# A change to a kernel

A Trainium2 kernel in raw Bass. Each change is traced through the code before it is run; then its result is given, and at the end why.

## The inputs

From the reference program:

~~~python
kernel_name = 'mk_lm_tower_d2_tok_ids256_r4_230e69'
~~~

The reference program's inputs, by name, type and shape:

~~~text
x: int32 [2, 1024]
L0_tok_W: float32 [50257, 64]
L0_attn_Wq: float32 [64, 64]
L0_attn_Wkv: float32 [128, 64]
L0_attn_Wproj: float32 [64, 64]
L0_attn_bproj: float32 [64]
L0_ffn_ln1_w: float32 [64]
L0_ffn_ln2_w: float32 [64]
L0_ffn_wq: float32 [64, 64]
L0_ffn_wk: float32 [32, 64]
L0_ffn_wv: float32 [32, 64]
L0_ffn_wo: float32 [64, 64]
L0_ffn_router_w: float32 [8, 64]
L0_ffn_w1: float32 [8, 170, 64]
L0_ffn_w2: float32 [8, 64, 170]
L0_ffn_w3: float32 [8, 170, 64]
L1_attn_u_w: float32 [192, 64]
L1_attn_u_b: float32 [192]
L1_attn_v_w: float32 [192, 64]
L1_attn_v_b: float32 [192]
L1_attn_o_w: float32 [64, 192]
L1_attn_o_b: float32 [64]
L1_attn_t_w: float32 [64, 64]
L1_attn_t_b: float32 [64]
L1_attn_pos_w: float32 [8, 1]
L1_attn_pos_b: float32 [8]
L1_attn_rpe_lw: float32 [3, 8, 8]
L1_attn_rpe_lb: float32 [3, 8]
L1_attn_out_w: float32 [192, 8]
L1_attn_out_b: float32 [192]
L1_ffn_weight: float32 [64, 64]
L1_ffn_bias: float32 [64]
~~~

## The kernel

This version passes the check below. Parts that the changes do not touch are left out, as marked.

~~~python
from contextlib import ExitStack
import numpy as np
import concourse.bass as bass
from concourse import mybir
F32 = mybir.dt.float32
F32R = mybir.dt.float32r
BF16 = mybir.dt.bfloat16
I32 = mybir.dt.int32
ALU = mybir.AluOpType
ACT = mybir.ActivationFunctionType
AXX = mybir.AxisListType.X
P = 128
B, N, C = 2, 1024, 64
NT = N // P
H1 = 8
NH, NKV, HD = 4, 2, 16
NE, HID = 8, 170
NPAIR = NE // 2
REM = HID - P
D1 = 192
R = 8
LAYERS = 3
L = N // 2
NB = N // L
NW = 3
WINDOW = {(0, 0): 0, (0, 1): 1, (1, 0): 2, (1, 1): 0}
NU = L // 2 // P
NM = L // P
NK = L // P
CONSTANTS = {n: i + 1 for i, n in enumerate(("geo_zero", "geo_ones", "va1_ones", "va2_zero", "va2_ones", "wst_zero",
# ... lines 31 to 37 stand in the diff
NTERM = 6
Q_SLOTS = ((1, 4, 1), (4, 6, 1), (0, 1, 1))
K_SLOTS = ((0, 5, 2), (1, 6, 4), (3, 4, 1))
MROW = HD * NTERM
KROWS = MROW + 3
TOPK_OFF = float(NE)
E_CUT = 2560
LAG = 4
GSLOTS = LAG + 1
ALL_PAIRS = 4 * NPAIR
DUOS = {(n, n3): None for n in range(ALL_PAIRS) for n3 in range(3)}
DUOS[4, 1], DUOS[5, 1] = 0, 1
# ... lines 50 to 56 stand in the diff
        items += [(i, (hh,), 0, 512, 0) for i in range(4) for hh in heads]
    for i, group in ((0, 4), (1, 2), (2, 1), (3, 1)):
        for a in range(0, len(heads), group):
            items.append((i, heads[a:a + group], c * 512, (i + 1) * P, 1))
# ... lines 61 to 70 stand in the diff
def diagonals_to(step):
    return sum(j >= 4 * COL_UNITS[k][1] for k, j in COL_STEPS[:step + 1])
TOP_LAG = 4
RING = []
for _m in range(len(TOP_UNITS)):
    _items = [("rows", _m, _n) for _n in range(len(ROW_ITEMS[_m]))]
    RING += _items[:TOP_LAG] + ([("top", _m - 1, 0)] if _m else []) + _items[TOP_LAG:]
RING.append(("top", len(TOP_UNITS) - 1, 0))
COLS_FROM = RING.index(("top", 0, 0)) + 8
RING_BANKS = (0, 1, 6)
def ring_per_step(step):
    k = COL_STEPS[step][0]
    if k < 5:
        return 1 if step % 8 == 7 else 2
    return 1
# ... lines 86 to 91 stand in the diff
for _s in range(len(COL_STEPS)):
    ORDER.append(("cols", _s, 0))
    if _s >= PV_LAG and _s % 2 == 0:
        ORDER.append(("pv", (_s - PV_LAG) // 2, 0))
    for _ in range(min(len(_todo), ring_per_step(_s))):
        ORDER.append(_todo.pop(0))
    ORDER += y_items(_s)
ORDER += [("pv", len(COL_STEPS) // 2 - _p, 0) for _p in range(PV_LAG // 2, 0, -1)] + [("y", 1, 0), ("yT", 0, 0), ("o", 0, 0)]
assert not _todo
RING_ORDER = [x for x in ORDER if x[0] not in ("cols", "pv")]
WCOLS = {}
_at = 0
for _n, _w in (("q1", P), ("kv1", 2 * P), ("proj1", P), ("q2", P), ("q2r", P), ("k2", 64), ("k2r", 64), ("v2", 64),
               ("wo2", P), ("v3", 2 * D1), ("u3", 2 * D1), ("o3", 3 * P), ("t3", P), ("w4", P),
               ("bproj", P), ("ub", 2 * D1), ("vb", 2 * D1), ("ob", P), ("tb", P), ("b4", P), ("ln2", P),
               ("ln1", 1), ("mask_c", P), ("mask_k", 16), ("eidx", P), ("enum", P)):
    WCOLS[_n] = (_at, _at + _w)
    _at += _w
WTOT = _at
RCOLS = {}
# ... lines 112 to 124 left out
def spread(v, dim, n):
    v = v.unsqueeze(dim)
    shape = list(v.shape)
    shape[dim] = n
    return v.broadcast_to(shape)
def build(nc, idx, emb, pe, wpack, rpack, epack, ident, bfc, rope, tm, tu, tk, out):
    with ExitStack() as ctx:
        def sb(name, shape, dt=F32):
            return ctx.enter_context(nc.sbuf_tensor(name, shape, dt))
        def sem(name):
            return ctx.enter_context(nc.semaphore(name))
# ... lines 136 to 142 left out
        arena = sb("arena", [P, 2 * NT * N])
        tu_s = sb("tu_s", [P, 2, NU, L])
        tk_s = sb("tk_s", [P, 2, NK, L // 2])
        h = sb("h", [P, NT, B, C])
        xc = sb("xc", [P, NT, B, C])
        sq = sb("sq", [P, NT, B, C])
        x1 = sb("x1", [P, NT, B, C])
        xT = sb("xT", [P, N])
        st = sb("st", [P, 12, NT * B])
        rw = sb("rw", [P, 8, NT * B * NE])
# ... lines 153 to 161 left out
        def EP(piece, name, lo, hi):
            a = ECOLS[name][0]
            return piece[:, a + lo:a + hi]
# ... lines 165 to 168 left out
        def plan(region, *parts):
            at, views = 0, []
            for shape, dt in parts:
                cols = int(np.prod(shape)) // (2 if dt == BF16 else 1)
                v = region[:, at:at + cols]
                at += cols
# ... lines 175 to 180 left out
            assert at <= region.shape[1], (at, region.shape)
            return views
        qst, kst, yT, pt = plan(arena, ([2, B * NH, 512], BF16), ([B * NKV, N], BF16), ([4, 512], F32), ([PT_SLOTS, 2, 512], F32))
        _, _, _, pieces_q0, pieces_k, pieces_q1, e_raw = plan(
            arena, ([B * NH, N], BF16), ([B * NKV, N], BF16), ([4, 512], F32),
            ([NTERM, 512], BF16), ([NTERM, 512], BF16), ([NTERM, 512], BF16), ([NSPLIT], F32))
        pieces_q = (pieces_q0, pieces_q1)
        _, _, rope_s, tm_s = plan(arena, ([B * NH, N], BF16), ([B * NKV, N], BF16), ([2, N], F32), ([2, NM, L], F32))
# ... lines 189 to 191 left out
        zacc = (xc[:].rearrange("p j b c -> p (j b c)"), sq[:].rearrange("p j b c -> p (j b c)"))
        us, vs, osp, prd = plan(arena, ([NT, 384], F32), ([NT, 384], F32), ([NB * NK, 2, 384], F32), ([4, 2, 384], F32))
        _, yT3 = plan(arena, ([NT, 384], F32), ([NT, 3, P], F32))
        gt2 = sb("gt2", [P, P])
        af = sb("af", [P, NK, 2, NW, D1])
        afx = sb("afx", [P, 2, NW, D1])
        cbd = sb("cbd", [P, 144])
        tmp = sb("tmp", [P, N])
        va2 = sb("va2", [P, NT, B, NKV, 32])
# ... lines 201 to 205 left out
        wst = sb("wst", [P, N], BF16)
        with ExitStack() as experts:
            e_hi, e_lo, xs = (experts.enter_context(nc.sbuf_tensor(n, sh, F32R)) for n, sh in (
                ("e_hi", [P, NSPLIT]), ("e_lo", [P, NSPLIT]), ("xs", [P, B, N])))
        share = sb("share", [P, 2 * NSPLIT + B * N])
        pe_s, va1, kf1, qf1, qr, kr_, gt, rh, geo = plan(
            share, ([NT, C], F32), ([NT, 132], F32), ([NT, B, C], F32), ([N], F32), ([N], F32), ([N], F32),
            ([2, L], F32), ([4, 2 * P], F32), ([2, NM, 32], F32))
        kr, krest = kr_[:, 0:512], kr_[:, 512:N]
        veo, y3, ssum = plan(share, ([2, NB, NU, 384], F32), ([2, 384], F32), ([2 * NB, 2, 384], F32))
        ld_idx, ld_pe, ld_rp, ld_id, ld_w, ld_bf, ld_rope, ld_m, ld_e, ld_u, ld_k = (
            sem(n) for n in ("ld_idx", "ld_pe", "ld_rp", "ld_id", "ld_w", "ld_bf", "ld_rope", "ld_m", "ld_e", "ld_u", "ld_k"))
# ... lines 218 to 220 left out
        def S(name):
            if name not in names:
                names[name] = sem(name)
            return names[name]
        def mm(o, l, r, start=True, stop=True, **kw):
            return nc.tensor.matmul(o, l, r, start=start, stop=stop, **kw)
        block = ctx.enter_context(nc.Block())
        @block.sync
        def _(sp):
            sp.dma_start(idx_s[:], idx).then_inc(ld_idx, 16)
            sp.dma_start(rp[:], rpack).then_inc(ld_rp, 16)
            sp.dma_start(idt[:], ident).then_inc(ld_id, 16)
            sp.dma_start(pe_s[:], pe).then_inc(ld_pe, 16)
            sp.dma_start(w[:], wpack).then_inc(ld_w, 16)
            sp.dma_start(rope_s[:], rope).then_inc(ld_rope, 16)
            for c in range(2):
                sp.dma_start(rope_k[64 * c:64 * c + 64], rope[0:64, :, c * 512:(c + 1) * 512]).then_inc(ld_rope, 16)
            sp.dma_start(bfc_s[:], bfc).then_inc(ld_bf, 16)
            sp.wait_ge(gathered[0], 8 * NT * B)
            sp.wait_ge(gathered[1], 8 * NT * B)
            for s in range(2):
                sp.dma_start(tm_s[:, s], tm[s]).then_inc(ld_m, 16)
            sp.dma_start(ew[:], epack[:, NSPLIT:ETOT]).then_inc(ld_e, 16)
            sp.dma_start(e_raw, epack[:, 0:NSPLIT]).then_inc(ld_e, 16)
            for s in range(2):
# ... lines 246 to 274 stand in the diff
                sp.dma_start(qst[MROW:KROWS, c, lo:lo + n], mrow[0:12 * n, m % 2]).then_inc(S("top_rows%d" % (m % 2)), 16)
            for a in range(2):
                sp.wait_ge(S("final"), a + 1)
                sp.dma_start(out[:, a * 512:(a + 1) * 512],
                             sq[:, 4 * a:4 * a + 4].rearrange("p j b c -> p (j b c)")).then_inc(S("stored"), 16)
            sp.wait_ge(S("stored"), 32)
        @block.gpsimd
        def _(pool):
            def step(ins):
                chain[0] += 1
                ins.then_inc(pool_chain, 1)
                pool.wait_ge(pool_chain, chain[0])
            chain = [0]
            pool.wait_ge(ld_idx, 16)
            for j in range(NT):
                for b in range(B):
                    n = j * B + b
                    nc.gpsimd.indirect_dma_start(
                        xc[:, j, b, :], None, emb,
# ... lines 294 to 304 left out
            pool.wait_ge(S("constants"), CONSTANTS["wpc_zero"])
            nc.gpsimd.memset(kst[MROW:KROWS], 1.0).then_inc(S("constants"), 1)
            pool.wait_ge(S("constants"), CONSTANTS["k_ones"])
            for n, (pcs, (first, end, by), value) in enumerate(((pieces_q0, Q_SLOTS[0], 1), (pieces_k, K_SLOTS[0], 2),
                                                                (pieces_q1, Q_SLOTS[0], 5))):
                pool.wait_ge(S("rounded"), value)
                nc.gpsimd.tensor_copy(pcs[:, first + by:end:by], spread(pcs[:, first], 1, 2)).then_inc(S("copies"), 1)
            pool.wait_ge(S("e_split"), 1)
            pool.wait_ge(S("k_pieces"), 1)
            pool.wait_ge(S("q_pieces"), 2)
            nc.gpsimd.tensor_tensor(e_lo[:, 0:E_CUT], e_raw[:, 0:E_CUT], e_hi[:, 0:E_CUT].bitcast(F32),
                                    ALU.subtract).then_inc(S("e_split"), 1)
            pool.wait_ge(S("af_done"), 2 * NK + 2)
            nc.gpsimd.tensor_tensor(e_lo[:, E_CUT:NSPLIT], e_raw[:, E_CUT:NSPLIT], e_hi[:, E_CUT:NSPLIT].bitcast(F32),
                                    ALU.subtract).then_inc(S("e_split"), 1)
            def top_pieces(m):
                _, c, heads = TOP_UNITS[m]
                n = 4 * len(heads)
                x, pcs = rw[:, m, 16:16 + n], mpc[:, m % 2, 0:3 * n].rearrange("p (q x) -> p q x", q=3)
                if c == 0:
                    pool.wait_ge(S("ring_read"), RING_ORDER.index(("rows", m, len(ROW_ITEMS[m]) - 1)) + 1)
                else:
                    pool.wait_ge(S("top_all"), m)
                if m >= 2:
                    pool.wait_ge(S("ring"), RING_ORDER.index(("top", m - 2, 0)) + 1)
                step(nc.gpsimd.tensor_copy(pcs[:, 0], x))
                step(nc.gpsimd.tensor_tensor(x, x, pcs[:, 0], ALU.subtract))
                step(nc.gpsimd.tensor_copy(pcs[:, 1], x))
                nc.gpsimd.tensor_tensor(pcs[:, 2], x, pcs[:, 1], ALU.subtract).then_inc(S("top_pieces"), 1)
            def diagonal(n):
                k, j = COL_STEPS[n]
                c = COL_UNITS[k][1]
                if j < 4 * c:
                    return
                lo = step_from(n)
                behind = P if c == 0 and j == 1 else 0
                v = pt[:, n % PT_SLOTS, :, lo - behind:lo + P]
                pool.wait_ge(S("exp_done"), n + 1)
                nc.gpsimd.affine_select(out=v, in_=v, pattern=[[0, 2], [1, P + behind]], compare_op=ALU.is_ge, fill=0.0,
                                        base=-behind, channel_multiplier=-1).then_inc(S("masked"), 1)
            for kind, x, y in ORDER:
                if kind == "rows" and y == len(ROW_ITEMS[x]) - 1:
                    top_pieces(x)
                elif kind == "cols":
                    diagonal(x)
            for t in range(4):
# ... lines 351 to 362 left out
            for n in range(NB * NK):
                kt, i = n // NB, n % NB
                for o in range(NB):
                    q = NB * n + o
                    pool.wait_ge(S("prd"), 2 * (q + 1))
                    if i == 0:
                        dst = osp[:, o * NK + kt]
# ... lines 370 to 377 left out
        def _(pe):
            def transposes(src, banks, ready, done, values=(1, 2)):
                for j in range(NT):
# ... lines 381 to 384 left out
                    if j % 4 == 3:
                        ins.then_inc(done, 1)
            def projection(x, weights, banks, done):
                for j in range(NT):
# ... lines 389 to 391 left out
                    if j % 4 == 3:
                        ins.then_inc(done, 1)
            def keep_warm(n, bank):
                for _ in range(n):
                    mm(ps[:, bank], ident_b, bfc_s[:, 0:512])
            pe.wait_ge(ld_rp, 16)
            pe.wait_ge(ld_id, 16)
            for i in range(LAYERS + 1):
# ... lines 400 to 404 left out
                if i == LAYERS - 1:
                    pe.wait_ge(ld_bf, 16)
                    keep_warm(7, 7)
# ... lines 408 to 418 left out
            keep_warm(6, 6)
# ... lines 420 to 433 left out
            keep_warm(4, 6)
            transposes(sq, 4, S("attn1"), S("T1b"))
            projection("xT1b", "proj1", 0, S("o1"))
# ... lines 437 to 447 left out
            def transfer(n, bank):
                lhs = gt2[:] if n == 2 * NK else gt[:, 1 - n % 2, n // 2 * P:(n // 2 + 1) * P]
# ... lines 450 to 452 left out
            for n in range(EARLY_AF):
# ... lines 454 to 456 left out
            pe.wait_ge(S("af_done"), EARLY_AF)
            transposes(sq, 2, S("n2"), S("T2"))
            def queries(c, banks):
                pe.wait_ge(S(("xT2_lo", "xT2_hi")[c]), 1)
                for x, name in enumerate(("q2", "q2r")):
# ... lines 462 to 464 left out
            for x, name in enumerate(("k2", "k2r")):
                for c in range(2):
                    ins = mm(ps[64 * c:64 * c + 64, 6 + x], W(name), xT[:, c * 512:(c + 1) * 512],
                             tile_position=(0, 64 * c), skip_group_check=True)
                ins.then_inc(S("qk2"), 1)
            queries(1, 0)
            def late_transfer(n):
                if n == EARLY_AF + 1:
                    pe.wait_ge(S("rope_read"), 2)
                if n >= EARLY_AF + 2:
                    pe.wait_ge(S("af_done"), n - 1)
                transfer(n, (2, 4)[(n - EARLY_AF) % 2])
            for n in range(EARLY_AF, EARLY_AF + 2):
                late_transfer(n)
            pe.wait_ge(S("rope_read"), 4)
            for j in range(NT):
                ins = mm(ps[:, 7, j * 64:(j + 1) * 64], xT[:, j * P:(j + 1) * P], W("v2"))
            ins.then_inc(S("v2"), 1)
            for n in range(EARLY_AF + 2, 2 * NK + 1):
                late_transfer(n)
# ... lines 485 to 491 stand in the diff
                taken[0] += 1
                if n >= len(RING_BANKS):
                    pe.wait_ge(S("ring_read"), n - len(RING_BANKS) + 1)
                return RING_BANKS[n % len(RING_BANKS)]
# ... lines 496 to 504 stand in the diff
                             kst[0:MROW, b * NKV + hh // 2, key0:key0 + wd], start=x == 0, stop=part == 0)
                if part == 1:
                    o = ps[:, bank, 0:len(heads) * wd].rearrange("p (h t) -> p h t", t=wd)[:, :, wd - P:wd]
                    ins = mm(o, ident_b, spread(mask_ts, 1, len(heads)), start=False, stop=True)
                ins.then_inc(S("ring"), 1)
            def top_transpose(m):
                n = 12 * len(TOP_UNITS[m][2])
                pe.wait_ge(S("top_pieces"), m + 1)
                bank = ring_bank()
                mm(ps[0:n, bank, 0:P], mpc[:, m % 2, 0:n], ident_b).then_inc(S("ring"), 1)
            def score_cols(n):
                k, j = COL_STEPS[n]
                b, c, hp = COL_UNITS[k]
                if n == 0:
                    pe.wait_ge(S("af_done"), 2 * NK + 1)
                if n >= 2:
                    pe.wait_ge(S("exp_done"), n - 1)
                m = TOP_OF[k]
                pe.wait_ge(S("top_rows%d" % (m % 2)), 16 * (m // 2 + 1))
                lo, bank = step_from(n), 2 + 2 * (n % 2)
                for x in range(2):
                    ins = mm(ps[:, bank + x, lo:512], kst[0:KROWS, b * NKV + hp, j * P:(j + 1) * P],
                             qst[0:KROWS, c, b * NH + 2 * hp + x, lo:512])
# ... lines 528 to 547 left out
            def y_transposes(b, c):
                k = COL_UNITS.index((b, c, 0))
                if k == 0:
                    pe.wait_ge(ld_e, 32)
# ... lines 552 to 557 left out
            def token_transposes(c):
                for b in range(B):
                    pe.wait_ge(S("ring_read"), RING_ORDER.index(("y", b, c)) + 1)
# ... lines 561 to 564 left out
            def out_projection(c):
                pe.wait_ge(S("ring_read"), RING_ORDER.index(("yT", c, 0)) + 1)
# ... lines 567 to 585 left out
            keep_warm(34, 7)
# ... lines 587 to 594 left out
            pe.wait_ge(S("e_split"), 3)
            pe.wait_ge(S("xs_lo"), B)
            for b in range(B):
                pe.wait_ge(S("xs_hi"), b + 1)
                for j in range(NT):
                    o = ps[:, 6, (j * B + b) * 8:(j * B + b + 1) * 8]
                    mm(o, xs[:, b, j * P:(j + 1) * P], EP(e_hi, "rt", 0, 8), start=True, stop=False)
# ... lines 602 to 605 left out
            def up(t, pr, n3):
# ... lines 607 to 613 left out
                for m, name in enumerate(("w1", "w3")):
# ... lines 615 to 617 left out
                    mm(o, EP(e_hi, name, tile * P, (tile + 1) * P), rhs, start=True, stop=False)
# ... lines 619 to 663 left out
            for n, (t, pr) in enumerate(order):
# ... lines 665 to 677 left out
            keep_warm(22, 6)
            transposes(x1, 2, S("n3"), S("T3"))
            def uv(n):
                tile = n % NT
                at = (tile // 4) * L + (1 - tile // 2 % 2) * (L // 2) + tile % 2 * P
                bank = 4 + n % 4 if n < NT else tile
                mm(ps[:, bank, 0:384], xT[:, at:at + P], W(("v3", "u3")[n // NT])).then_inc(S("uv"), 1)
# ... lines 685 to 693 left out
            for n in range(NB * NK):
# ... lines 695 to 710 left out
            def back_transposes(unit):
                if unit == 0:
                    pe.wait_ge(S("prd"), PRODUCTS * (NB * NK))
# ... lines 714 to 730 left out
            for unit in range(NB * NU):
# ... lines 732 to 736 left out
                for kt in range(NK):
                    pe.wait_ge(S("spectra"), NB * kt + blk + 1)
                    for s in range(2):
                        ins = mm(ps[:, 2 * (unit % 2) + s, 0:384], tk_s[:, s, kt, u * P:(u + 1) * P],
                                 osp[:, blk * NK + kt, s], start=(kt == 0), stop=(kt == NK - 1))
# ... lines 742 to 747 left out
            keep_warm(4, 3)
            transposes(xc, 4, S("d3"), S("T3b"))
            projection("xT3b", "t3", 0, S("t3"))
            keep_warm(46, 7)
# ... lines 752 to 754 left out
        def _(act):
# ... lines 756 to 760 left out
            def evac(bank, done_wait, value, out_sem, scale=None):
                act.wait_ge(done_wait, value)
# ... lines 763 to 766 left out
            def squares(i, src):
                for a in range(2):
                    act.wait_ge(S("centred"), 2 * (i - (i > 2)) + a + 1)
                    nc.scalar.activation(sq[:, 4 * a:4 * a + 4], src[:, 4 * a:4 * a + 4], ACT.Square).then_inc(S("squared"), 1)
            loads = [0]
            def next_function(func):
                nc.scalar.activation(unused[:, loads[0]:loads[0] + 1], idt[0:1, 0:1], func)
                loads[0] += 1
            act.wait_ge(ld_id, 16)
            next_function(ACT.Sqrt)
# ... lines 777 to 785 left out
            squares(0, xc)
            act.wait_ge(S("mean_squares"), NORMS["var1"])
# ... lines 788 to 791 left out
            next_function(ACT.Exp)
            act.wait_ge(S("qmin"), 1)
            nc.scalar.activation(qf1[:], tmp[:], ACT.Exp).then_inc(S("qexp"), 1)
            for a in range(2):
                act.wait_ge(S("kmin"), a + 1)
                nc.scalar.activation(kf1[:, 4 * a:4 * a + 4], kf1[:, 4 * a:4 * a + 4], ACT.Exp).then_inc(S("kexp"), 1)
            for a in range(2):
                act.wait_ge(S("kf1"), a + 1)
                nc.scalar.copy(va1[:, 4 * a:4 * a + 4, 0:P].rearrange("p j (b c) -> p j b c", b=B),
                               ps[:, 2 * a:2 * a + 2].rearrange("p a (g b k c) -> p (a g) b k c", g=2, b=B, k=2)[:, :, :, 1, :]).then_inc(S("va1"), 1)
            next_function(ACT.Sqrt)
            evac(4, S("T1b"), 1, S("xT1b_lo"))
            for s in range(2):
                act.wait_ge(S("gf"), s + 1)
                nc.scalar.copy(gt[:, s], ps[:, 4 + s]).then_inc(S("gt_done"), 1)
            nc.scalar.copy(gt2[:, 1:P], ps[:, 4, 1:P]).then_inc(S("gt_done"), 1)
            act.wait_ge(S("gf"), 3)
            nc.scalar.copy(gt2[:, 0:1], ps[:, 6, 0:1]).then_inc(S("gt_done"), 1)
            def af_copy(n, bank):
                act.wait_ge(S("afp"), n + 1)
# ... lines 812 to 827 stand in the diff
                act.wait_ge(S(("rotated", "rest")[part]), value)
                dst = pcs[:, first:end:by] if part else pcs[:, first]
                nc.scalar.copy(dst, spread(src, 1, 2) if part else src).then_inc(S("rounded"), 1)
            act.wait_ge(S("gf"), 3)
            piece(1, 1, pieces_q0, Q_SLOTS, 0, qr[:, 0:512])
            piece(2, 2, pieces_k, K_SLOTS, 0, kr)
            piece(3, 1, pieces_q0, Q_SLOTS, 1, tmp[:, 0:512])
            piece(4, 2, pieces_k, K_SLOTS, 1, krest)
# ... lines 836 to 857 stand in the diff
                act.wait_ge(S("pv"), UNIT_END[k] // 2)
                if k >= 4:
                    b, c, _ = COL_UNITS[k - 4]
                    act.wait_ge(S("ring"), RING_ORDER.index(("y", b, c)) + 1)
# ... lines 862 to 870 stand in the diff
                    act.wait_ge(S("pv"), (n - PT_SLOTS) // 2 + 1)
                lo, bank = step_from(n), 2 + 2 * (n % 2)
                nc.scalar.activation(pt[:, n % PT_SLOTS, :, lo:512], ps[:, bank:bank + 2, lo:512], ACT.Exp,
                                     scale=HD ** -0.5).then_inc(S("exp_done"), 1)
                if n - 4 in UNIT_END[:-1]:
                    y_copy(UNIT_END.index(n - 4))
            y_copy(len(COL_UNITS) - 2)
            y_copy(len(COL_UNITS) - 1)
            next_function(ACT.Sqrt)
            for a in (1, 0):
                act.wait_ge(S("ring_read"), RING_ORDER.index(("o", a, 0)) + 1)
                nc.scalar.activation(sq[:, 4 * a:4 * a + 4], x1[:, 4 * a:4 * a + 4], ACT.Square).then_inc(S("squared"), 1)
            act.wait_ge(S("mean_squares"), NORMS["var2b"])
            nc.scalar.activation(st[:, 3], st[:, 2], ACT.Sqrt).then_inc(S("roots"), 1)
            next_function(ACT.Exp)
            for b in range(B):
                act.wait_ge(S("Te"), b + 1)
                nc.scalar.copy(xs[:, b, 0:512], ps[:, (0, 4)[b]]).then_inc(S("xs_lo"), 1)
            act.wait_ge(S("lmax"), 1)
            nc.scalar.activation(rw[:, 1], rw[:, 0], ACT.Exp).then_inc(S("lexp"), 1)
            next_function(ACT.Silu)
# ... lines 892 to 908 left out
            next_function(ACT.Sqrt)
            squares(3, xc)
            act.wait_ge(S("mean_squares"), NORMS["var3"])
            nc.scalar.activation(st[:, 3], st[:, 2], ACT.Sqrt).then_inc(S("roots"), 1)
            next_function(ACT.Silu)
# ... lines 914 to 924 left out
            next_function(ACT.Sqrt)
            for unit in range(NB * NU):
# ... lines 927 to 929 left out
                nc.scalar.copy(tmp[:, 0:384], ps[:, 2 * (unit % 2), 0:384]).then_inc(S("inv_even"), 1)
# ... lines 931 to 936 left out
            squares(4, xc)
            act.wait_ge(S("mean_squares"), NORMS["var3b"])
            nc.scalar.activation(st[:, 3], st[:, 2], ACT.Sqrt, scale=1.0 / D1).then_inc(S("roots"), 1)
            next_function(ACT.Silu)
            for a in range(2):
                act.wait_ge(S("e3"), a + 1)
                v = xc[:, 4 * a:4 * a + 4]
                nc.scalar.activation(v, v, ACT.Silu).then_inc(S("xr"), 1)
            next_function(ACT.Sqrt)
            squares(5, xc)
            act.wait_ge(S("mean_squares"), NORMS["var4"])
# ... lines 948 to 950 left out
        def _(dve):
# ... lines 952 to 957 left out
            def evac(bank, done_wait, value, out_sem, scale=None):
                dve.wait_ge(done_wait, value)
                if scale is None:
                    V.tensor_copy(xT[:, 512:N], ps[:, bank]).then_inc(out_sem, 1)
                else:
                    V.tensor_scalar(xT[:, 512:N], ps[:, bank], scale, None, ALU.mult).then_inc(out_sem, 1)
            def per_token(v):
                return spread(v, 2, C)
            def flat3(t):
                return t[:].rearrange("p j b c -> p (j b) c")
            def flat2(t):
                return t[:].rearrange("p j b c -> p (j b c)")
            def half3(t, a):
                return t[:, 4 * a:4 * a + 4].rearrange("p j b c -> p (j b) c")
            def half2(t, a):
                return t[:, 4 * a:4 * a + 4].rearrange("p j b c -> p (j b c)")
            def halfj(t, a):
                return t[:, 4 * a:4 * a + 4].rearrange("p j b c -> p j (b c)")
            def hst(k, a):
                return st[:, k, 8 * a:8 * a + 8]
            def square_sums(i, halves=(0, 1)):
# ... lines 979 to 991 stand in the diff
                for a in range(2):
                    V.tensor_tensor(half3(dst, a), half3(src, a), spread(hst(k, a), 2, C), ALU.mult).then_inc(done, 1)
            def add_bank(t, banks, ready):
                def complete(a):
                    dve.wait_ge(ready, a + 1)
                    step(V.tensor_tensor(half2(t, a), half2(t, a), ps[:, banks + a], ALU.add))
                return complete
            def weigh(n):
                dve.wait_ge(S("wb"), n + 1)
                dve.wait_ge(S("down"), n + 1)
                if n >= 2:
                    dve.wait_ge(S("zsum"), n - 1)
                V.tensor_tensor(zp_[:, n % 2], ps[:, 5 + n % 2], wb[:, n % 2], ALU.mult).then_inc(S("zpair"), 1)
            dve.wait_ge(ld_rp, 16)
            def square(i):
                dve.wait_ge(S("r_h"), i + 1)
                if i >= 1:
                    dve.wait_ge(S("r_ss"), i)
                V.tensor_tensor(rh[:, 1], rh[:, 0], rh[:, 0], ALU.mult).then_inc(S("r_sq"), 1)
# ... lines 1011 to 1021 left out
            def embed(a):
# ... lines 1023 to 1026 left out
                step(V.tensor_tensor(h[:, js], xc[:, js], spread(pe_s[:, js], 2, B), ALU.add))
            centre(0, S("mean_squares"), embed)
# ... lines 1029 to 1031 left out
            scale_rows(sq, xc, 4, S("n1"))
# ... lines 1033 to 1038 left out
            V.tensor_scalar(tmp[:], qps, 0.0, None, ALU.min).then_inc(S("qmin"), 1)
# ... lines 1040 to 1054 left out
                g = slice(8 * a, 8 * a + 8)
                dve.wait_ge(S("kexp"), a + 1)
                V.scalar_tensor_tensor(out=kf3[:, g], in0=kps[:, g], scalar=0.0, in1=kf3[:, g], op0=ALU.max,
                                       op1=ALU.add).then_inc(S("kf1"), 1)
            dve.wait_ge(S("qexp"), 1)
            V.scalar_tensor_tensor(out=qf1[:], in0=qps, scalar=0.0, in1=qf1[:], op0=ALU.max, op1=ALU.add).then_inc(S("qf1"), 1)
            dve.wait_ge(S("ctx1"), 1)
            dve.wait_ge(ld_w, 16)
            V.tensor_tensor(cbd[:, 0:P], ps[:, 6, 0:P], W("mask_c"), ALU.mult).then_inc(S("cbd"), 1)
            V.tensor_scalar(cbd[:, P:144], W("mask_k"), ps[:, 6, P:P + 1], None, ALU.mult).then_inc(S("cbd"), 1)
            nd = ps[:, 0:4].rearrange("p a (g x) -> p (a g) x", g=2)
            den = rw[:, 0].rearrange("p (j g) -> p j g", g=16)
            for a in range(2):
                js = slice(4 * a, 4 * a + 4)
                dve.wait_ge(S("nd1"), a + 1)
                step(V.tensor_scalar(den[:, js], nd[:, js, P:144], 1e-6, None, ALU.max))
                step(V.reciprocal(den[:, js], den[:, js]))
                V.tensor_tensor(sq[:, js].rearrange("p j b (g d) -> p j (b g) d", d=8),
                                nd[:, js, 0:P].rearrange("p j (g d) -> p j g d", d=8),
                                spread(den[:, js], 3, 8), ALU.mult).then_inc(S("attn1"), 1)
# ... lines 1075 to 1081 stand in the diff
            step(V.tensor_tensor(st[:, 5], st[:, 5], st[:, 1], ALU.mult))
            V.tensor_scalar(st[:, 5], st[:, 5], 1.0 / C, 1e-6, ALU.mult, ALU.add).then_inc(S("mean_squares"), 1)
            step(V.tensor_tensor(flat3(x1), flat3(xc), per_token(st[:, 4]), ALU.mult))
            dve.wait_ge(S("roots"), NORMS["rms2"])
            step(V.reciprocal(st[:, 7], st[:, 6]))
            scale_rows(sq, x1, 7, S("n2"))
            evac(3, S("T2"), 2, S("xT2_hi"), scale=W("ln1"))
            dve.wait_ge(ld_rope, 48)
            def turn(n, banks, dst, rest, tables):
                dve.wait_ge(S("qk2"), 2 * n + 1)
                V.tensor_tensor(dst, ps[:, banks], tables[0], ALU.mult).then_inc(S("rope_read"), 1)
                dve.wait_ge(S("qk2"), 2 * n + 2)
                V.tensor_tensor(rest, ps[:, banks + 1], tables[1], ALU.mult).then_inc(S("rope_read"), 1)
                dve.wait_ge(S("rope_read"), 2 * n + 2)
                V.tensor_tensor(dst, dst, rest, ALU.add).then_inc(S("rotated"), 1)
            def rest_of(value, x, pcs, slots, rest):
                dve.wait_ge(S("rounded"), value)
                V.tensor_tensor(rest, x, pcs[:, slots[0][0]], ALU.subtract).then_inc(S("rest"), 1)
            def last_piece(value, pcs, slots, rest, done):
                dve.wait_ge(S("rounded"), value)
                V.tensor_tensor(pcs[:, slots[2][0]], rest, pcs[:, slots[1][0]], ALU.subtract).then_inc(done, 1)
            turn(0, 4, qr[:, 0:512], tmp[:, 0:512], [rope_s[:, x, 0:512] for x in range(2)])
            turn(1, 6, kr, krest, [rope_k[:, x] for x in range(2)])
            rest_of(1, qr[:, 0:512], pieces_q0, Q_SLOTS, tmp[:, 0:512])
            rest_of(2, kr, pieces_k, K_SLOTS, krest)
            last_piece(3, pieces_q0, Q_SLOTS, tmp[:, 0:512], S("q_pieces"))
            last_piece(4, pieces_k, K_SLOTS, krest, S("k_pieces"))
# ... lines 1109 to 1116 stand in the diff
                i, heads, _, wd, part = ROW_ITEMS[m][item]
                at = heads[0] - TOP_UNITS[m][2][0]
                src = ps[:, RING_BANKS[n % 3], 0:len(heads) * wd].rearrange("p (h t) -> p h t", t=wd)
                V.tensor_reduce(top_view(m, part)[:, at:at + len(heads), i], src, AXX, ALU.max, negate=True).then_inc(S("ring_read"), 1)
# ... lines 1121 to 1127 stand in the diff
                                spread(dn, 3, HD), ALU.mult).then_inc(S("ring_read"), 1)
            for n, (kind, x, y) in enumerate(RING_ORDER):
                bank = RING_BANKS[n % 3]
                dve.wait_ge(S("ring"), n + 1)
                if kind == "rows":
                    reduce_rows(n, x, y)
                    if y == len(ROW_ITEMS[x]) - 1 and TOP_UNITS[x][1] == 1:
                        cols = 4 * len(TOP_UNITS[x][2])
                        dve.wait_ge(S("ring_read"), n + 1)
                        V.tensor_tensor(rw[:, x, 16:16 + cols], rw[:, x, 0:cols], rw[:, x, 16:16 + cols],
                                        ALU.min).then_inc(S("top_all"), 1)
                elif kind == "top":
                    rows = 12 * len(TOP_UNITS[x][2])
                    if x >= 2:
                        dve.wait_ge(S("top_rows%d" % (x % 2)), 16 * (x // 2))
                    V.tensor_copy(mrow[0:rows, x % 2], ps[0:rows, bank, 0:P]).then_inc(S("ring_read"), 1)
                elif kind == "y":
                    divide(n, x, y)
                elif kind == "yT":
                    V.tensor_copy(xT[:, x * 512:(x + 1) * 512], ps[:, bank]).then_inc(S("ring_read"), 1)
# ... lines 1148 to 1150 left out
            V.tensor_scalar(st[:, 2], st[:, 1], 1.0 / C, 1e-6, ALU.mult, ALU.add).then_inc(S("mean_squares"), 1)
            dve.wait_ge(S("roots"), NORMS["rms2b"])
            step(V.reciprocal(st[:, 4], st[:, 3]))
            for a in range(2):
                step(V.tensor_tensor(half3(xc, a), half3(x1, a), spread(hst(4, a), 2, C), ALU.mult))
                step(V.tensor_tensor(halfj(xc, a), halfj(xc, a), spread(W("ln2"), 1, 4), ALU.mult))
                hi, lo = (fhl[:, 4 * a:4 * a + 4, :, q, :].rearrange("p j b c -> p (j b) c") for q in range(2))
                V.tensor_copy(hi.bitcast(F32R), half3(xc, a)).then_inc(S("fhl"), 1)
                dve.wait_ge(S("fhl"), 2 * a + 1)
                V.tensor_tensor(lo, half3(xc, a), hi, ALU.subtract).then_inc(S("fhl"), 1)
            for b in range(B):
                dve.wait_ge(S("Te"), 3 + b)
                V.tensor_copy(xs[:, b, 512:N], ps[:, (1, 5)[b]]).then_inc(S("xs_hi"), 1)
            step(V.tensor_tensor(flat2(h), flat2(h), flat2(x1), ALU.add))
            g3 = lambda k: rw[:, k].rearrange("p (g e) -> p g e", e=NE)
# ... lines 1166 to 1208 left out
            w16, r16 = (rw[:, k].rearrange("p (j e) -> p j e", e=B * NE) for k in (7, 0))
# ... lines 1210 to 1223 left out
            centre(3, S("mean_squares"), add_bank(h, 0, S("moe")))
            dve.wait_ge(S("roots"), NORMS["std3"])
            step(V.reciprocal(st[:, 4], st[:, 3]))
            scale_rows(x1, xc, 4, S("n3"))
            dve.wait_ge(S("T3"), 2)
            V.tensor_copy(xT[:, L:L + L // 2], ps[:, 3, 0:L // 2][:, ::-1]).then_inc(S("xT3_hi"), 1)
            V.tensor_copy(xT[:, L + L // 2:N], ps[:, 3, L // 2:L]).then_inc(S("xT3_hi"), 1)
# ... lines 1231 to 1243 left out
            def spectra(kt, o):
                q = NB * (NB * kt + 1) + o
                dve.wait_ge(S("part"), 2 * (q + 1))
                V.tensor_tensor(osp[:, o * NK + kt], osp[:, o * NK + kt], ssum[:, (kt % 2) * NB + o],
                                ALU.add).then_inc(S("spectra"), 1)
            dve.wait_ge(S("af_done"), 2 * NK + 2)
            for n in range(NB * NK):
# ... lines 1251 to 1264 left out
            for o in range(NB):
                spectra(NK - 1, o)
            step(V.tensor_tensor(flat2(h), flat2(h), flat2(x1), ALU.add))
            step(V.tensor_tensor(xc[:].rearrange("p j b c -> p j (b c)"), x1[:].rearrange("p j b c -> p j (b c)"),
                                 spread(W("ob"), 1, NT), ALU.subtract))
            dve.wait_ge(S("uv_silu"), 2 * NT)
            for unit in range(NB * NU):
# ... lines 1272 to 1275 left out
                step(V.tensor_tensor(y3[:, 0], tmp[:, 0:384], odd, ALU.add))
                V.tensor_tensor(y3[:, 1], tmp[:, 0:384], odd, ALU.subtract).then_inc(S("inv_read"), 1)
                dve.wait_ge(S("inv_read"), unit + 1)
                at = 4 * (unit // NU) + unit % NU
                V.tensor_tensor(y3[:, 0], y3[:, 0], us[:, at], ALU.mult).then_inc(S("y3"), 1)
                V.tensor_tensor(y3[:, 1], y3[:, 1], us[:, at + NU], ALU.mult).then_inc(S("y3"), 1)
            for a in range(2):
                dve.wait_ge(S("o3"), a + 1)
                V.tensor_tensor(half2(xc, a), half2(xc, a), ps[:, 6 + a], ALU.subtract).then_inc(S("d3"), 1)
            evac(5, S("T3b"), 2, S("xT3b_hi"))
            for a in range(2):
                dve.wait_ge(S("t3"), a + 1)
                V.tensor_tensor(halfj(xc, a), ps[:, a].rearrange("p (j x) -> p j x", j=4), spread(W("tb"), 1, 4),
                                ALU.add).then_inc(S("centred"), 1)
            square_sums(4)
            V.tensor_copy(st[:, 2], st[:, 1]).then_inc(S("mean_squares"), 1)
# ... lines 1292 to 1294 left out
            scale_rows(xc, xc, 4, S("e3"))
            def add_branch(a):
                dve.wait_ge(S("xr"), a + 1)
                step(V.tensor_tensor(half2(h, a), half2(h, a), half2(xc, a), ALU.add))
            centre(5, S("mean_squares"), add_branch)
            dve.wait_ge(S("roots"), NORMS["std4"])
            step(V.reciprocal(st[:, 4], st[:, 3]))
            scale_rows(sq, xc, 4, S("n4"))
# ... lines 1303 to 1308 left out
def positions():
    pos = np.arange(N, dtype=np.float32)[:, None]
# ... lines 1311 to 1315 left out
def rope_tables():
    inv = (1.0 / 10000.0 ** (np.arange(0, HD, 2, dtype=np.float32) / HD)).astype(np.float32)
    f = np.outer(np.arange(N, dtype=np.float32), inv).astype(np.float32)
# ... lines 1319 to 1322 left out
def fourier_tables():
# ... lines 1324 to 1336 left out
    return (lay(tm, NM), lay(tu, NU), lay(tk, NK),
            alt.reshape(NM, P, 2).transpose(1, 0, 2).reshape(P, -1).astype(np.float32))
def kernel(**inputs):
# ... lines 1340 to 1452 left out
    return np.ascontiguousarray(np.asarray(o).reshape(P, NT, B, C).transpose(2, 1, 0, 3).reshape(B, N, C))
~~~

## The check

Each version is built for the chip and then run in the instruction-level simulator with its race detector on. The run must end, and the outputs must be finite and agree with the reference within bounds. A version can fail by a data race, a semaphore race, a deadlock, NaN or inf, wrong values, a read of memory that it has not written, or a refusal by the build. The simulator fills memory that was never written with NaN and refuses most reads of bytes that still belong to an earlier tile. The race detector takes semaphore waits and drains, with what follows from them, as order. Queue order serves between TensorE's matmuls and transposes, except in the row-tile case below; on another engine it does not order a compute instruction's write after an earlier compute instruction's read, whatever the distance. It also counts as data races, when nothing orders them, two engines on one PSUM bank and 32-partition quadrant, reads included; two matmuls from different row tiles of one tiling mode into one bank and quadrant; and two Pool instructions in which different Q7 cores both read or both write the same 16 partitions, the cores being counted from each operand's start partition. A wait on an engine's compute instruction covers its earlier compute instructions. Most reads of SBUF or PSUM bytes last written under another tensor's name are refused, padding included.

## Change 1, to the kernel above

~~~diff
--- before.py
+++ after.py
@@ -31,7 +31,7 @@
                                              "wpc_zero", "k_ones"))}
 NORMS = {"var1": 1, "var2": 2, "msq2": 3, "var2b": 4, "var3": 5, "var3b": 6, "var4": 7,
          "std1": 1, "std2": 2, "rms2": 3, "rms2b": 4, "std3": 5, "rms3b": 6, "std4": 7}
-EARLY_AF = 7
+EARLY_AF = 5
 PRODUCTS = 2 * NB
 GR = R + 1
 NEG = -1.0e30
@@ -50,7 +50,7 @@
 for _d in range(2, ALL_PAIRS // 2 - 1):
     DUOS[2 * _d + 2, 1] = _d
 DUOS[ALL_PAIRS - 1, 2] = ALL_PAIRS // 2 - 1
-TOP_UNITS = [(0, 0, (0, 1, 2, 3)), (0, 1, (0, 1)), (0, 1, (2, 3)), (1, 1, (0, 1)), (1, 1, (2, 3)), (1, 0, (0, 1, 2, 3))]
+TOP_UNITS = [(0, 0, (0, 1)), (0, 0, (2, 3)), (0, 1, (0, 1)), (0, 1, (2, 3)), (1, 1, (0, 1)), (1, 1, (2, 3)), (1, 0, (0, 1, 2, 3))]
 def row_items(c, heads):
     items = []
     if c == 1:
@@ -61,10 +61,11 @@
     return items
 ROW_ITEMS = [row_items(c, heads) for _, c, heads in TOP_UNITS]
 COL_UNITS = [(0, 0, 0), (0, 0, 1), (0, 1, 0), (0, 1, 1), (1, 1, 0), (1, 1, 1), (1, 0, 0), (1, 0, 1)]
-TOP_OF = [0, 0, 1, 2, 3, 4, 5, 5]
+TOP_OF = [0, 1, 2, 3, 4, 5, 6, 6]
 COL_STEPS = [(k, j) for k, (_, c, _) in enumerate(COL_UNITS) for j in range(4 * c + 4)]
 UNIT_END = [sum(4 * c + 4 for _, c, _ in COL_UNITS[:k + 1]) for k in range(len(COL_UNITS))]
 PT_SLOTS = 8
+WARM = 12
 def step_from(step):
     k, j = COL_STEPS[step]
     return max(0, j * P - COL_UNITS[k][1] * 512)
@@ -86,6 +87,7 @@
 def y_items(step):
     return {UNIT_END[2]: [("y", 0, 0)], UNIT_END[4]: [("y", 0, 1)],
             UNIT_END[5] + 6: [("y", 1, 1)], UNIT_END[5] + 7: [("yT", 1, 0), ("o", 1, 0)]}.get(step, [])
+STACKED = (48, 48, 48, 48, 64, 64, 64)
 PV_LAG = 6
 ORDER = list(RING[:COLS_FROM])
 _todo = list(RING[COLS_FROM:])
@@ -246,29 +248,32 @@
                 sp.dma_start(tu_s[:, s], tu[s]).then_inc(ld_u, 16)
             for s in range(2):
                 sp.dma_start(tk_s[:, s], tk[s]).then_inc(ld_k, 16)
-            def stack_q(b, c, done):
-                for hh in range(NH):
+            def stack_q(b, c, heads, done):
+                for hh in heads:
                     at = 16 * (b * NH + hh)
                     sp.dma_start(qst[0:MROW, c, b * NH + hh],
                                  pieces_q[c][at:at + 16].rearrange("p n t -> p (n t)")).then_inc(done, 16)
-            def stack_k(b, c, done):
-                for g in range(NKV):
-                    at = 64 * c + 16 * (b * NKV + g)
-                    sp.dma_start(kst[0:MROW, b * NKV + g, c * 512:(c + 1) * 512],
-                                 pieces_k[at:at + 16].rearrange("p n t -> p (n t)")).then_inc(done, 16)
+            def stack_k(b, c, g, done):
+                at = 64 * c + 16 * (b * NKV + g)
+                sp.dma_start(kst[0:MROW, b * NKV + g, c * 512:(c + 1) * 512],
+                             pieces_k[at:at + 16].rearrange("p n t -> p (n t)")).then_inc(done, 16)
             sp.wait_ge(S("q_pieces"), 1)
             sp.wait_ge(S("copies"), 1)
-            stack_q(0, 0, S("stacks0"))
+            stack_q(0, 0, (0, 1), S("stacks0"))
+            stack_q(0, 0, (2, 3), S("stacks1"))
             sp.wait_ge(S("k_pieces"), 1)
             sp.wait_ge(S("copies"), 2)
-            stack_k(0, 1, S("stacks1"))
+            for g in range(NKV):
+                stack_k(0, 1, g, S("stacks%d" % (2 + g)))
             sp.wait_ge(S("q_pieces"), 2)
             sp.wait_ge(S("copies"), 3)
-            stack_q(0, 1, S("stacks1"))
-            stack_k(1, 0, S("stacks2"))
-            stack_k(1, 1, S("stacks2"))
-            stack_q(1, 1, S("stacks2"))
-            stack_q(1, 0, S("stacks3"))
+            for g in range(NKV):
+                stack_q(0, 1, (2 * g, 2 * g + 1), S("stacks%d" % (2 + g)))
+            stack_q(1, 0, range(NH), S("stacks6"))
+            for c in range(2):
+                for g in range(NKV):
+                    stack_k(1, c, g, S("stacks4"))
+            stack_q(1, 1, range(NH), S("stacks5"))
             for m, (b, c, heads) in enumerate(TOP_UNITS):
                 sp.wait_ge(S("ring_read"), RING_ORDER.index(("top", m, 0)) + 1)
                 lo, n = b * NH + heads[0], len(heads)
@@ -485,7 +490,7 @@
             pe.wait_ge(S("rope_read"), 6)
             pe.wait_ge(ld_bf, 16)
             pe.wait_ge(S("constants"), CONSTANTS["k_ones"])
-            keep_warm(4, 1)
+            keep_warm(WARM, 1)
             taken = [0]
             def ring_bank():
                 n = taken[0]
@@ -496,9 +501,10 @@
             def score_rows(m, n):
                 b, c, _ = TOP_UNITS[m]
                 i, heads, key0, wd, part = ROW_ITEMS[m][n]
-                if n == 0 and m in (0, 1, 3, 5):
-                    group = (0, 1, 3, 5).index(m)
-                    pe.wait_ge(S("stacks%d" % group), (96, 96, 128, 64)[group])
+                if n == 0:
+                    pe.wait_ge(S("stacks%d" % m), STACKED[m])
+                    if m == 4:
+                        pe.wait_ge(S("stacks5"), STACKED[5])
                 bank = ring_bank()
                 for x, hh in enumerate(heads):
                     ins = mm(ps[:, bank, x * wd:(x + 1) * wd], qst[0:MROW, c, b * NH + hh, i * P:(i + 1) * P],
@@ -812,16 +818,15 @@
                 dst = afx[:, 1] if n == 2 * NK else af[:, n // 2, n % 2]
                 nc.scalar.copy(dst.rearrange("p d c -> p (d c)").rearrange("p (x c) -> p x c", x=2),
                                ps[:, bank:bank + 2, 0:288]).then_inc(S("af_done"), 1)
+            squares(1, xc)
             for n in range(EARLY_AF):
                 af_copy(n, (2, 6, 4)[n % 3])
-                if n == 2:
-                    squares(1, xc)
+                if n == 0:
                     act.wait_ge(S("mean_squares"), NORMS["var2"])
                     nc.scalar.activation(st[:, 3], st[:, 2], ACT.Sqrt).then_inc(S("roots"), 1)
-                if n == 4:
+                if n == 1:
                     act.wait_ge(S("mean_squares"), NORMS["msq2"])
                     nc.scalar.activation(st[:, 6], st[:, 5], ACT.Sqrt).then_inc(S("roots"), 1)
-            next_function(ACT.Exp)
             evac(2, S("T2"), 1, S("xT2_lo"), scale=W("ln1"))
             def piece(n, value, pcs, slots, part, src):
                 first, end, by = slots[part]
@@ -836,22 +841,19 @@
             act.wait_ge(S("k_pieces"), 1)
             act.wait_ge(S("copies"), 2)
             for g in range(NKV):
-                act.dma_start(kst[0:MROW, g, 0:512], pieces_k[16 * g:16 * g + 16].rearrange("p n t -> p (n t)")).then_inc(S("stacks0"), 16)
+                act.dma_start(kst[0:MROW, g, 0:512],
+                              pieces_k[16 * g:16 * g + 16].rearrange("p n t -> p (n t)")).then_inc(S("stacks%d" % g), 16)
+            piece(5, 3, pieces_q1, Q_SLOTS, 0, qr[:, 512:N])
             for n in range(EARLY_AF, EARLY_AF + 2):
                 af_copy(n, (2, 4)[(n - EARLY_AF) % 2])
+            piece(6, 3, pieces_q1, Q_SLOTS, 1, tmp[:, 512:N])
             act.wait_ge(S("v2"), 1)
             act.wait_ge(S("constants"), CONSTANTS["va2_ones"])
             nc.scalar.copy(va2[:, :, :, :, 0:HD],
                            ps[:, 7].rearrange("p (j b k d) -> p j b k d", j=NT, b=B, k=NKV)).then_inc(S("va2"), 1)
-            late = list(range(EARLY_AF + 2, 2 * NK + 1))
-            for n in late[:3]:
+            for n in range(EARLY_AF + 2, 2 * NK + 1):
                 af_copy(n, (2, 4)[(n - EARLY_AF) % 2])
-            piece(5, 3, pieces_q1, Q_SLOTS, 0, qr[:, 512:N])
-            for n in late[3:4]:
-                af_copy(n, (2, 4)[(n - EARLY_AF) % 2])
-            piece(6, 3, pieces_q1, Q_SLOTS, 1, tmp[:, 512:N])
-            for n in late[4:]:
-                af_copy(n, (2, 4)[(n - EARLY_AF) % 2])
+            next_function(ACT.Exp)
             act.wait_ge(S("af_done"), 1)
             nc.scalar.copy(afx[:, 0], af[:, 0, 0]).then_inc(S("af_done"), 1)
             def y_copy(k):
@@ -862,9 +864,8 @@
                 nc.scalar.copy(yT[:, k % 4], ps[:, 7]).then_inc(S("yT"), 1)
             for n, (k, j) in enumerate(COL_STEPS):
                 act.wait_ge(S("cols"), n + 1)
-                if n == 0:
-                    for group, value in enumerate((96, 96, 128, 64)):
-                        act.wait_ge(S("stacks%d" % group), value)
+                for group in {0: (0, 1, 6), 1: (2, 3, 4), 3: (5,)}.get(n, ()):
+                    act.wait_ge(S("stacks%d" % group), STACKED[group])
                 if n == 4:
                     act.wait_ge(S("e_split"), 3)
                 if n >= PT_SLOTS:
@@ -979,13 +980,15 @@
                 for n, a in enumerate(halves):
                     dve.wait_ge(S("squared"), 2 * i + n + 1)
                     step(V.tensor_reduce(hst(1, a), half3(sq, a), AXX, ALU.add))
-            def centre(i, var_sem, complete=None):
+            def centre(i, var_sem, complete=None, between=None):
                 for a in range(2):
                     if complete:
                         complete(a)
                     step(V.tensor_reduce(hst(0, a), half3(h, a), AXX, ALU.add))
                     V.scalar_tensor_tensor(out=half3(xc, a), in0=spread(hst(0, a), 2, C), scalar=-1.0 / C, in1=half3(h, a),
                                            op0=ALU.mult, op1=ALU.add).then_inc(S("centred"), 1)
+                if between:
+                    between()
                 square_sums(i)
                 V.tensor_scalar(st[:, 2], st[:, 1], 1.0 / C, 1e-5, ALU.mult, ALU.add).then_inc(var_sem, 1)
             def scale_rows(dst, src, k, done):
@@ -1075,7 +1078,10 @@
             step(V.tensor_tensor(h[:].rearrange("p j b c -> p j (b c)"), h[:].rearrange("p j b c -> p j (b c)"),
                                  spread(W("bproj"), 1, NT), ALU.add))
             evac(5, S("T1b"), 2, S("xT1b_hi"))
-            centre(1, S("mean_squares"), add_bank(h, 0, S("o1")))
+            def split_experts():
+                dve.wait_ge(ld_e, 32)
+                V.tensor_copy(e_hi[:], e_raw).then_inc(S("e_split"), 1)
+            centre(1, S("mean_squares"), add_bank(h, 0, S("o1")), split_experts)
             dve.wait_ge(S("roots"), NORMS["std2"])
             step(V.reciprocal(st[:, 4], st[:, 3]))
             step(V.tensor_tensor(st[:, 5], st[:, 4], st[:, 4], ALU.mult))
@@ -1109,8 +1115,6 @@
             turn(2, 0, qr[:, 512:N], tmp[:, 512:N], [rope_s[:, x, 512:N] for x in range(2)])
             rest_of(5, qr[:, 512:N], pieces_q1, Q_SLOTS, tmp[:, 512:N])
             last_piece(6, pieces_q1, Q_SLOTS, tmp[:, 512:N], S("q_pieces"))
-            dve.wait_ge(ld_e, 32)
-            V.tensor_copy(e_hi[:], e_raw).then_inc(S("e_split"), 1)
             def top_view(m, part):
                 return rw[:, m, 16 * part:16 * part + 16].rearrange("p (h i) -> p h i", i=4)
             def reduce_rows(n, m, item):
@@ -1121,7 +1125,7 @@
             def divide(n, b, c):
                 y = ps[:, RING_BANKS[n % 3]].rearrange("p (j h d) -> p j h d", j=4, h=NH)
                 at = 16 * (2 * b + c)
-                dn = rw[:, 6, at:at + 16].rearrange("p (j h) -> p j h", h=NH)
+                dn = rw[:, 7, at:at + 16].rearrange("p (j h) -> p j h", h=NH)
                 step(V.tensor_copy(dn, y[:, :, :, HD]))
                 step(V.reciprocal(dn, dn))
                 V.tensor_tensor(sq[:, 4 * c:4 * c + 4, b, :].rearrange("p j (h d) -> p j h d", d=HD), y[:, :, :, 0:HD],
~~~

### Trace

**Step 1. Hunks in diff order.**
- `EARLY_AF` 7→5: shifts transfers between the early and late banks.
- `TOP_UNITS` goes from six entries to seven; the old unit 0 becomes `(0,0,(0,1))` and `(0,0,(2,3))`. `TOP_OF` is renumbered and `WARM = 12` is added.
- `STACKED` is added, seven thresholds.
- The sync queue's stack DMAs are regrouped over `stacks0`..`stacks6`.
- `keep_warm(WARM, 1)`: more matmuls into bank 1.
- `score_rows` waits on `STACKED[m]`, plus `stacks5` at m == 4.
- ACT: `squares(1, xc)` goes ahead of the af copies, the root waits move, pieces 5 and 6 move earlier, and the Exp load moves later.
- ACT stack DMAs go to `stacks0/1`; the waits before Exp are spread over n = 0, 1, 3.
- DVE: the `e_hi` split moves into `centre(1)` through `between`.
- `divide` uses `rw[:, 7]` instead of `rw[:, 6]`.

**Step 2. Do the stack counts match?** `stacks0`: two q DMAs, 32, and ACT's g = 0, 16, give 48. `stacks1` is the same with g = 1. `stacks2` and `stacks3`: one k DMA and two q DMAs each, 48. `stacks4`: four k DMAs, 64. `stacks5` and `stacks6`: four q DMAs each, 64. `STACKED = (48, 48, 48, 48, 64, 64, 64)` agrees, and every wait is for the full sum. Unit 2 needs k of group 0 in both halves: `stacks0` was waited for at m = 0 and `stacks2` at m = 2. Unit 4 needs k of batch 1 and q(1,1): `stacks4` and `stacks5`. The sums close.

**Step 3. Does Exp overwrite pieces still being stacked?** From column 8192 of the arena, each `pt` slot is 1024 columns. `pieces_q0` is 8192..9728, `pieces_k` 9728..11264, `pieces_q1` 11264..12800, and `e_raw` starts at 12800. Slot 0 lies in q0, whose DMAs are groups 0, 1, 6: waited for at n = 0. Slots 1 and 2 reach k: groups 0..4 by n = 1. Slot 3 is in q1: groups 2, 3, 5 by n = 3. Slot 4 and later reach `e_raw`, guarded by `act.wait_ge(S("e_split"), 3)` at n = 4. No exposed bytes.

**Step 4. May `e_hi` be written at `centre(1)`?** `e_hi` appears to alias the start of `share`: `pe_s` 0..512, `va1` to 1568, `kf1` to 2592, `qf1` to 3616. NSPLIT's definition is left out, so the exact end is not known. PE is the last reader of `va1`, `kf1` and `qf1`; DVE has passed `ctx1` and both `nd1` waits before `o1`. `qr`, at 3616, would matter only for a larger NSPLIT. `e_raw` is ordered by `dve.wait_ge(ld_e, 32)`, and its DMA needs only the gathers. No fault is visible.

**Step 5. Early and late transfers.** Early n = 0..4 use banks 2, 6, 4, 2, 6. T2 into bank 2 waits for `af_done` 5. Late n = 5..8 use 2, 4, 2, 4; n = 6 waits for `rope_read` 2, n = 7 for `af_done` 6, n = 8 for 7. ACT's piece 5 waits for `rotated` 3, whose queries PE issues before the late transfers; piece 6 waits for DVE's third `rest`, which needs `rounded` 5. No cycle there.

**Step 6. Ring order by hand.** Row counts are now 6, 6, 14, 14, 14, 14, 11. RING indices: rows0 0-5, rows1 0-3 at 6-9, top0 10, rows1 4-5 at 11-12, rows2 0-3 at 13-16, top1 17, rows2 4-13 at 18-27, rows3 0-3 at 28-31, top2 32, rows3 4-13 at 33-42, rows4 0-3 at 43-46, top3 47; later top4 62, top5 77, top6 85. `COLS_FROM` = 18. After step 7, 18 + 15 = 33 items are out, so top2 precedes step 8. After step 15, 48: top3 precedes step 16. After steps 23, 31 and 39: 63, 78, 86. Each column unit finds its top transpose issued, and `_todo` empties.

**Step 7. Does the renumbering reach every semaphore that counts units?** `top_rows%d` counts by parity: m = 6 waits for 64 on the even one, which units 0, 2, 4, 6 supply. `top_pieces` is one per unit, waited at m + 1. `top_all` remains. The increment is on DVE:
`if y == len(ROW_ITEMS[x]) - 1 and TOP_UNITS[x][1] == 1:` … `.then_inc(S("top_all"), 1)`.
So only c == 1 units add. The wait is in Pool's `top_pieces(m)`, which no hunk touches:
`if c == 0: pool.wait_ge(S("ring_read"), ...)`, `else: pool.wait_ge(S("top_all"), m)`.
Before the change the c == 1 units were 1, 2, 3, 4, so after unit m the count was m. Now they are 2, 3, 4, 5, so after unit m the count is m − 1.

**Step 8. Running it.** m = 0 and 1 have c == 0 and pass through `ring_read`. At m = 2, DVE ends unit 2's rows (index 27) and `top_all` becomes 1. Pool waits for `top_all >= 2`. The second increment comes after unit 3's last row item, index 42. On PE, top2 stands at index 32: `pe.wait_ge(S("top_pieces"), m + 1)` waits for 3, and only Pool's `top_pieces(2)` gives the third increment. PE's queue cannot go round that wait, so rows3 items 4..13, at 33..42, are never issued. DVE then waits for `ring` at top2. PE waits on Pool, Pool on DVE, DVE on PE. Apart from this cycle, the final total is 4, so m = 5's wait for 5 could never be met.

**Step 9. Could anything else add to `top_all`?** The printed increment is the sole one, and in the version before the change its total of four exactly met m = 1..4. An extra one in a left-out line would have made those waits early there. The cycle stands.

**Step 10. Remaining places.** `divide` moves to row 7 because unit 6 now holds `rw[:, 6]`; row 7's other printed use, `w16`, is later. `keep_warm(12, 1)` stays on one engine in bank 1 before the ring takes it. With two heads, `mpc[:, m % 2, 0:24]` and `mrow[0:24]` agree with the `qst` destination of 3 × 2 × 512.

**Step 11. Weighing.** Every moved read traced has a closing wait, with no race found ahead of the ring. The stale `top_all` threshold stops PE, Pool and DVE on every schedule at unit 2, before the columns of unit 2 can be scored. The forecast is a deadlock.

Verdict before the run: it deadlocks (chance of passing: 3 in 100).

### Result

The version deadlocked.

~~~text
DeadlockException: Deadlock detected!
simulate(): machine quiescent with 5 timeline(s) still parked — deadlock:
  Core 0: DVE waits for PE, PE waits for PL, PL waits for DVE.
  Core 0: DVE is stuck at I-2919 (EventSemaphore, just before kernel.py:1147): ring (Sem139) is 32 and must be >= 33. PE I-737 (Matmult, kernel.py:228) would add 1, but comes 1 instruction after I-736, where PE is stuck; 61 more instructions would add to it.
  Core 0: PE is stuck at I-736 (EventSemaphore, just before kernel.py:228): top_pieces (Sem135) is 2 and must be >= 3. PL I-228 (TensorTensor, kernel.py:338) would add 1, but comes 4 instructions after I-221, where PL is stuck; 4 more instructions would add to it.
  Core 0: PL is stuck at I-221 (EventSemaphore, just before kernel.py:335): top_all (Sem138) is 1 and must be >= 2. DVE I-2942 (TensorTensor, kernel.py:1141) would add 1, but comes 12 instructions after I-2919, where DVE is stuck; 2 more instructions would add to it.
  Core 0: SP is stuck at I-104 (DMACopy, kernel.py:280): ring_read (Sem126) is 32 and must be >= 33. DVE I-2920 (TensorCopy, kernel.py:1147) would add 1, but comes 1 instruction after I-2919, where DVE is stuck; 61 more instructions would add to it.
  Core 0: ACT is stuck at I-2236 (EventSemaphore, just before kernel.py:874): cols (Sem180) is 8 and must be >= 9. PE I-741 (Matmult, kernel.py:228) would add 1, but comes 4 instructions after I-736, where PE is stuck; 39 more instructions would add to it.
~~~

## Trying a fix

Steps 7 and 8 found this fault. The message matches: PL I-221 has top_all 1 and needs 2, PE I-736 has top_pieces 2 and needs 3, DVE I-2919 has ring 32 and needs 33. The repair must count only c == 1 units in Pool's threshold.

~~~diff
--- before.py
+++ after.py
@@ -330,5 +330,5 @@
                     pool.wait_ge(S("ring_read"), RING_ORDER.index(("rows", m, len(ROW_ITEMS[m]) - 1)) + 1)
                 else:
-                    pool.wait_ge(S("top_all"), m)
+                    pool.wait_ge(S("top_all"), sum(u[1] == 1 for u in TOP_UNITS[:m + 1]))
                 if m >= 2:
                     pool.wait_ge(S("ring"), RING_ORDER.index(("top", m - 2, 0)) + 1)
~~~

Units 2, 3, 4 and 5 now wait for 1, 2, 3 and 4, the counts DVE reaches after each unit's minimum, so every wait is exact and still covers its own unit. The even top_rows total of 64 and the ring positions of top3 to top6 also close. The risk is a fault hidden behind unit 2, such as a left-out use of rw row 7 or a late reader of the shared arena; none shows in the printed lines. Chance of passing: 88 in 100.

The patched version passed the check.

The pass confirms that with Pool's thresholds at 1, 2, 3 and 4 the run ends with correct outputs; the patched version was not run on a chip. The patch cures the fault, adds no order beyond each unit's own minimum and gives up no part of the change. The risk named for left-out uses of `rw` row 7 and of the arena did not show. No run tested each hunk alone.

## Why change 1 failed

The code gives the deciding rule: a wait must be reachable by increments that do not stand behind it. Before the change, the units with c == 1 stood at 1, 2, 3, 4, so a unit's position in `TOP_UNITS` happened to equal the number of such units finished, and the wait for `m` was exact. A chip would hang too (not run): the Trainium skill's page on debugging hangs lists unsatisfiable semaphore waits as a cause.

The trace in hindsight. The forecast of a deadlock was right, and steps 7 and 8 decided it. The recounted row items (6, 6, 14, 14, 14, 14, 11), the ring indices of step 6 and the stack sums of step 2 hold. Step 9's doubt about a hidden increment is settled: the message shows `top_all` at 1, one increment to come and two more, four in all. Step 4 rested on left-out lines for the size of `e_hi`, and step 5 for PE's early banks; the pass of the patched version, which differs from the failing one only in the repaired wait, shows that the checker finds no fault there.

To carry over. When a list of work units gains or loses an entry, recount each semaphore wait whose threshold is a unit's index, against increments that only some kinds of unit make. Follow the first unmet one to the engine that would have to supply it.
